# Layer weight loads split into sixteen transfers, issued one per attention slot on the sync queue, with one completion semaphore per layer

A Trainium2 kernel in raw Bass, reviewed for correctness before it was run.

## The reference

~~~python
import numpy as np
import jax
import jax.numpy as jnp
def _softmax(x, axis=-1):
    return jax.nn.softmax(x, axis=axis)
def _gelu(x):
    return jax.nn.gelu(x, approximate=True)
def _silu(x):
    return jax.nn.silu(x)
def _sigmoid(x):
    return jax.nn.sigmoid(x)
def _layernorm(x, axis=-1, eps=1e-05):
    m = jnp.mean(x, axis=axis, keepdims=True)
    v = jnp.var(x, axis=axis, keepdims=True)
    return (x - m) / jnp.sqrt(v + eps)
def _scatter_add(tgt, idx, src, axis=0):
    return tgt.at[idx].add(src)
def _segment_sum(src, seg, n):
    return jax.ops.segment_sum(src, seg, n)
kernel_name = 'mk_cond_seq_d2_seqx_r8_4e81e3'
def setup_inputs(seed: int=0):
    np.random.seed(seed)
    _w = jnp.asarray
    def _rec_inputs():
        import jax
        import jax.numpy as jnp
        _rk = jax.random.key(seed)
        x = 1.648e-05 + 1 * jax.random.normal(jax.random.fold_in(_rk, 1), (2, 512, 144), jnp.float32)
        _lenS = 512 - jax.random.randint(jax.random.fold_in(_rk, 7), (2,), 0, max(1, 512 // 4) + 1, jnp.int32)
        _lenS2 = 512 - jax.random.randint(jax.random.fold_in(_rk, 8), (2,), 0, max(1, 512 // 4) + 1, jnp.int32)
        cond_1152 = 0.00914911 + 1.00357 * jax.random.normal(jax.random.fold_in(_rk, 11), (2, 144), jnp.float32)
        return (x, cond_1152)
    x, cond_1152 = _rec_inputs()
    def _L0_cond_setup():
        import jax, jax.numpy as jnp
        import numpy as np
        NUM_HEADS = 16
        NUM_EXPERTS = 4
        TOP_K = 2
        LN_EPS = 1e-06
        def _ln(h):
            mu = jnp.mean(h, axis=-1, keepdims=True)
            var = jnp.var(h, axis=-1, keepdims=True)
            return (h - mu) * jax.lax.rsqrt(var + LN_EPS)
        def _modulate(h, shift, scale):
            return h * (1.0 + scale[:, None, :]) + shift[:, None, :]
        key = jax.random.key(seed)
        ks = jax.random.split(key, 12)
        B, N, C = (8, 128, 144)
        H = 4 * C
        E = NUM_EXPERTS
        s = 0.02
        return {'x': jax.random.normal(ks[0], (B, N, C), jnp.float32), 'c': jax.random.normal(ks[1], (B, C), jnp.float32), 'w_adaln': jax.random.normal(ks[2], (C, 6 * C), jnp.float32) * s, 'b_adaln': jnp.zeros((6 * C,), jnp.float32), 'w_qkv': jax.random.normal(ks[3], (C, 3 * C), jnp.float32) * s, 'b_qkv': jnp.zeros((3 * C,), jnp.float32), 'w_proj': jax.random.normal(ks[4], (C, C), jnp.float32) * s, 'b_proj': jnp.zeros((C,), jnp.float32), 'w_gate': jax.random.normal(ks[5], (C, E), jnp.float32) * s, 'w1': jax.random.normal(ks[6], (E, C, H), jnp.float32) * s, 'b1': jnp.zeros((E, H), jnp.float32), 'w2': jax.random.normal(ks[7], (E, H, C), jnp.float32) * s, 'b2': jnp.zeros((E, C), jnp.float32)}
    _L0_cond_all = _L0_cond_setup()
    _L0_cond_in = {k: v for k, v in _L0_cond_all.items() if k in ('w_adaln', 'b_adaln', 'w_qkv', 'b_qkv', 'w_proj', 'b_proj', 'w_gate', 'w1', 'b1', 'w2', 'b2')}
    del _L0_cond_all
    def _L1_cond_setup():
        import jax, jax.numpy as jnp
        import numpy as np
        B, N, D = (8, 128, 144)
        H = 16
        HD = D // H
        HID = 4 * D
        EPS = 1e-06
        def _ln(x):
            mu = jnp.mean(x, axis=-1, keepdims=True)
            var = jnp.mean(jnp.square(x - mu), axis=-1, keepdims=True)
            return (x - mu) * jax.lax.rsqrt(var + EPS)
        def _modulate(x, shift, scale):
            return x * (1.0 + scale[:, None, :]) + shift[:, None, :]
        def _attn(x, w_qkv, b_qkv, w_proj, b_proj):
            b, n, d = x.shape
            qkv = (x @ w_qkv + b_qkv).reshape(b, n, 3, H, HD)
            q = qkv[:, :, 0].transpose(0, 2, 1, 3)
            k = qkv[:, :, 1].transpose(0, 2, 1, 3)
            v = qkv[:, :, 2].transpose(0, 2, 1, 3)
            scores = jnp.einsum('bhnd,bhmd->bhnm', q, k) * HD ** (-0.5)
            attn = jax.nn.softmax(scores, axis=-1)
            out = jnp.einsum('bhnm,bhmd->bhnd', attn, v)
            out = out.transpose(0, 2, 1, 3).reshape(b, n, d)
            return out @ w_proj + b_proj
        key = jax.random.key(seed)
        ks = jax.random.split(key, 12)
        s = 0.02
        return {'x': jax.random.normal(ks[0], (B, N, D), jnp.float32), 't_emb': jax.random.normal(ks[1], (B, D), jnp.float32), 'w_qkv': jax.random.normal(ks[2], (D, 3 * D), jnp.float32) * s, 'b_qkv': jax.random.normal(ks[3], (3 * D,), jnp.float32) * s, 'w_proj': jax.random.normal(ks[4], (D, D), jnp.float32) * s, 'b_proj': jax.random.normal(ks[5], (D,), jnp.float32) * s, 'w_fc1': jax.random.normal(ks[6], (D, HID), jnp.float32) * s, 'b_fc1': jax.random.normal(ks[7], (HID,), jnp.float32) * s, 'w_fc2': jax.random.normal(ks[8], (HID, D), jnp.float32) * s, 'b_fc2': jax.random.normal(ks[9], (D,), jnp.float32) * s, 'w_ada': jax.random.normal(ks[10], (D, 6 * D), jnp.float32) * s, 'b_ada': jax.random.normal(ks[11], (6 * D,), jnp.float32) * s}
    _L1_cond_all = _L1_cond_setup()
    _L1_cond_in = {k: v for k, v in _L1_cond_all.items() if k in ('w_qkv', 'b_qkv', 'w_proj', 'b_proj', 'w_fc1', 'b_fc1', 'w_fc2', 'b_fc2', 'w_ada', 'b_ada')}
    del _L1_cond_all
    return {'x': x, 'cond_1152': cond_1152, 'L0_cond_w_adaln': _L0_cond_in['w_adaln'], 'L0_cond_b_adaln': _L0_cond_in['b_adaln'], 'L0_cond_w_qkv': _L0_cond_in['w_qkv'], 'L0_cond_b_qkv': _L0_cond_in['b_qkv'], 'L0_cond_w_proj': _L0_cond_in['w_proj'], 'L0_cond_b_proj': _L0_cond_in['b_proj'], 'L0_cond_w_gate': _L0_cond_in['w_gate'], 'L0_cond_w1': _L0_cond_in['w1'], 'L0_cond_b1': _L0_cond_in['b1'], 'L0_cond_w2': _L0_cond_in['w2'], 'L0_cond_b2': _L0_cond_in['b2'], 'L1_cond_w_qkv': _L1_cond_in['w_qkv'], 'L1_cond_b_qkv': _L1_cond_in['b_qkv'], 'L1_cond_w_proj': _L1_cond_in['w_proj'], 'L1_cond_b_proj': _L1_cond_in['b_proj'], 'L1_cond_w_fc1': _L1_cond_in['w_fc1'], 'L1_cond_b_fc1': _L1_cond_in['b_fc1'], 'L1_cond_w_fc2': _L1_cond_in['w_fc2'], 'L1_cond_b_fc2': _L1_cond_in['b_fc2'], 'L1_cond_w_ada': _L1_cond_in['w_ada'], 'L1_cond_b_ada': _L1_cond_in['b_ada']}
def reference(x, cond_1152, L0_cond_w_adaln, L0_cond_b_adaln, L0_cond_w_qkv, L0_cond_b_qkv, L0_cond_w_proj, L0_cond_b_proj, L0_cond_w_gate, L0_cond_w1, L0_cond_b1, L0_cond_w2, L0_cond_b2, L1_cond_w_qkv, L1_cond_b_qkv, L1_cond_w_proj, L1_cond_b_proj, L1_cond_w_fc1, L1_cond_b_fc1, L1_cond_w_fc2, L1_cond_b_fc2, L1_cond_w_ada, L1_cond_b_ada):
    import jax
    import jax.numpy as jnp
    def _L0_cond_ref(x, c, w_adaln, b_adaln, w_qkv, b_qkv, w_proj, b_proj, w_gate, w1, b1, w2, b2):
        import jax, jax.numpy as jnp
        import numpy as np
        NUM_HEADS = 16
        NUM_EXPERTS = 4
        TOP_K = 2
        LN_EPS = 1e-06
        def _ln(h):
            mu = jnp.mean(h, axis=-1, keepdims=True)
            var = jnp.var(h, axis=-1, keepdims=True)
            return (h - mu) * jax.lax.rsqrt(var + LN_EPS)
        def _modulate(h, shift, scale):
            return h * (1.0 + scale[:, None, :]) + shift[:, None, :]
        B, N, C = x.shape
        nh = NUM_HEADS
        hd = C // nh
        mod = jax.nn.silu(c) @ w_adaln + b_adaln
        sh_msa, sc_msa, g_msa, sh_mlp, sc_mlp, g_mlp = jnp.split(mod, 6, axis=-1)
        h = _modulate(_ln(x), sh_msa, sc_msa)
        qkv = (h @ w_qkv + b_qkv).reshape(B, N, 3, nh, hd).transpose(2, 0, 3, 1, 4)
        q, k, v = (qkv[0], qkv[1], qkv[2])
        attn = jax.nn.softmax(jnp.einsum('bhqd,bhkd->bhqk', q, k) * hd ** (-0.5), axis=-1)
        o = jnp.einsum('bhqk,bhkd->bhqd', attn, v).transpose(0, 2, 1, 3).reshape(B, N, C)
        o = o @ w_proj + b_proj
        x = x + g_msa[:, None, :] * o
        xn = _modulate(_ln(x), sh_mlp, sc_mlp)
        xf = xn.reshape(-1, C)
        gate_logits = xf @ w_gate
        topk_logits, topk_idx = jax.lax.top_k(gate_logits, TOP_K)
        gates = jax.nn.softmax(topk_logits, axis=-1)
        cw = jnp.sum(jax.nn.one_hot(topk_idx, NUM_EXPERTS, dtype=xf.dtype) * gates[..., None], axis=1)
        hmid = jax.nn.gelu(jnp.einsum('tc,ech->eth', xf, w1) + b1[:, None, :], approximate=True)
        eo = jnp.einsum('eth,ehc->etc', hmid, w2) + b2[:, None, :]
        moe = jnp.einsum('te,etc->tc', cw, eo).reshape(B, N, C)
        return x + g_mlp[:, None, :] * moe
    def _L1_cond_ref(x, t_emb, w_qkv, b_qkv, w_proj, b_proj, w_fc1, b_fc1, w_fc2, b_fc2, w_ada, b_ada):
        import jax, jax.numpy as jnp
        import numpy as np
        B, N, D = (8, 128, 144)
        H = 16
        HD = D // H
        HID = 4 * D
        EPS = 1e-06
        def _ln(x):
            mu = jnp.mean(x, axis=-1, keepdims=True)
            var = jnp.mean(jnp.square(x - mu), axis=-1, keepdims=True)
            return (x - mu) * jax.lax.rsqrt(var + EPS)
        def _modulate(x, shift, scale):
            return x * (1.0 + scale[:, None, :]) + shift[:, None, :]
        def _attn(x, w_qkv, b_qkv, w_proj, b_proj):
            b, n, d = x.shape
            qkv = (x @ w_qkv + b_qkv).reshape(b, n, 3, H, HD)
            q = qkv[:, :, 0].transpose(0, 2, 1, 3)
            k = qkv[:, :, 1].transpose(0, 2, 1, 3)
            v = qkv[:, :, 2].transpose(0, 2, 1, 3)
            scores = jnp.einsum('bhnd,bhmd->bhnm', q, k) * HD ** (-0.5)
            attn = jax.nn.softmax(scores, axis=-1)
            out = jnp.einsum('bhnm,bhmd->bhnd', attn, v)
            out = out.transpose(0, 2, 1, 3).reshape(b, n, d)
            return out @ w_proj + b_proj
        ada = jax.nn.silu(t_emb) @ w_ada + b_ada
        shift_a, scale_a, gate_a, shift_f, scale_f, gate_f = jnp.split(ada, 6, axis=-1)
        x = x + gate_a[:, None, :] * _attn(_modulate(_ln(x), shift_a, scale_a), w_qkv, b_qkv, w_proj, b_proj)
        h = _modulate(_ln(x), shift_f, scale_f)
        h = jax.nn.gelu(h @ w_fc1 + b_fc1, approximate=True) @ w_fc2 + b_fc2
        return x + gate_f[:, None, :] * h
    x = _L0_cond_ref(x, cond_1152, L0_cond_w_adaln, L0_cond_b_adaln, L0_cond_w_qkv, L0_cond_b_qkv, L0_cond_w_proj, L0_cond_b_proj, L0_cond_w_gate, L0_cond_w1, L0_cond_b1, L0_cond_w2, L0_cond_b2)
    x = _L1_cond_ref(x, cond_1152, L1_cond_w_qkv, L1_cond_b_qkv, L1_cond_w_proj, L1_cond_b_proj, L1_cond_w_fc1, L1_cond_b_fc1, L1_cond_w_fc2, L1_cond_b_fc2, L1_cond_w_ada, L1_cond_b_ada)
    return x
_drawn_inputs = setup_inputs
def setup_inputs(seed=0):
    import zlib
    import numpy as np
    out = dict(_drawn_inputs(seed))
    spreads = {'L0_cond_b_adaln': (0.0, 0.543),
     'L0_cond_b_qkv': (0.0, 0.8),
     'L0_cond_b_proj': (0.0, 0.436),
     'L0_cond_b1': (0.0, 0.8),
     'L0_cond_b2': (0.0, 0.707)}
    factors = {'cond_1152': 2.848,
     'L0_cond_w_adaln': 3.024,
     'L0_cond_w_qkv': 8.0,
     'L0_cond_w_proj': 8.0,
     'L0_cond_w_gate': 5.685,
     'L0_cond_w1': 7.248,
     'L0_cond_w2': 6.61,
     'L1_cond_w_qkv': 8.0,
     'L1_cond_b_qkv': 8.0,
     'L1_cond_w_proj': 8.0,
     'L1_cond_b_proj': 57.674,
     'L1_cond_w_fc1': 6.724,
     'L1_cond_b_fc1': 26.282,
     'L1_cond_w_fc2': 6.51,
     'L1_cond_b_fc2': 63.759,
     'L1_cond_w_ada': 5.663,
     'L1_cond_b_ada': 8.0}
    for name, (base, spread) in spreads.items():
        noise = np.random.default_rng([zlib.crc32(name.encode()), seed]).standard_normal(out[name].shape)
        drawn = base * np.exp(spread * noise) if base else spread * noise
        out[name] = jnp.asarray(drawn.astype(out[name].dtype))
    for name, factor in factors.items():
        out[name] = (out[name] * factor).astype(out[name].dtype)
    return out
~~~

## The kernel before

This version passed the check below.

Parts that the change does not touch are left out, as marked.

~~~python
from contextlib import ExitStack
import concourse.bass as bass
from concourse import mybir
F32 = mybir.dt.float32
BF16 = mybir.dt.bfloat16
I32 = mybir.dt.int32
ALU = mybir.AluOpType
ACT = mybir.ActivationFunctionType
AX = mybir.AxisListType
P = 128
B, N, C = 2, 512, 144
NT = N // P
NH, HD = 16, 9
CR = C - P
E, HID = 4, 4 * C
CH = E * HID // P
E2 = E // 2
CHH = CH // 2
CH1 = -(-HID // P)
L = 2
EPS = 1e-6
SCALE = HD ** -0.5
PARTS = 3
PAIRS = PARTS * PARTS * HD
MROW = 96
MPARTS = 2
SROWS = MROW + MPARTS
G = 4
HG = NH // G
UNIT_LEAD = 7
OW = 32
STACK = {0: ((0, 2), (16, 1), (32, 0)), 1: ((49, 1), (65, 0)), 2: ((82, 0),)}
BIAS_ROWS = (48, 81, 98)
ROWS = 99
MASK1, MASK2 = 49, 82
WCOLS = {}
_at = 0
for _name, _n in (("qkv0", 3 * C), ("proj0", C), ("gate", E), ("w1", E * HID),
                  ("qkv1", 3 * C), ("proj1", C), ("fc1", HID)):
    WCOLS[_name] = (_at, _n)
    _at += _n
WN = _at
def schedule():
    s = [("ada", 0, 0), ("lnstat",), ("ln", 0, 0), ("ada", 0, 1), ("ada", 0, 2), ("turn", 0, 0, "a"), ("ln", 0, 1),
         ("qkv", 0, 0), ("turn", 0, 1, "a"), ("qkv", 0, 1), ("ada", 1, 0), ("ada", 1, 1), ("ada", 1, 2)]
    s += [("max", 0, u) for u in range(UNIT_LEAD)]
    for l in range(L):
        n0 = B * l
# ... lines 49 to 55 left out
        for g in range(B * HG):
            for k in range(NT):
                s += [("slot", n0, g, k)] + after.get((g, k), [])
        s += [("tail", n0, 0)]
        if l == 0:
            s += [("fc1", 0, 0, 0, 5), ("tail", n0, 1), ("tail", n0, 2), ("osplit", l, 1), ("fc1", 0, 0, 5, CHH),
                  ("turn", l, 1, "a"), ("fc2", 0, 0, 0), ("proj", l, 1), ("ln", l, 3), ("fc2", 0, 0, 1),
                  ("fc1", 0, 1, 0, CHH), ("turn", l, 1, "b"), ("fc2", 0, 1, 0), ("gate", 1), ("fc2", 0, 1, 1),
                  ("ln", 1, 0), ("fc1", 1, 0, 0, CHH), ("turn", 1, 0, "a"), ("fc2", 1, 0, 0), ("qkv", 1, 0),
                  ("fc2", 1, 0, 1)]
            s += [("fc1", 1, 1, 0, 6), ("max", B, 0), ("fc1", 1, 1, 6, CHH), ("max", B, 1), ("fc2", 1, 1, 0),
                  ("max", B, 2), ("max", B, 3), ("fc2", 1, 1, 1), ("ln", 1, 1), ("max", B, 4), ("max", B, 5),
                  ("max", B, 6)]
        else:
            s += [("mlp1", 0), ("tail", n0, 1), ("tail", n0, 2), ("osplit", l, 1), ("turn", l, 1, "a"),
                  ("proj", l, 1), ("ln", l, 3), ("mlp2", 0), ("turn", l, 1, "b"), ("mlp1", 1), ("mlp2", 1)]
    return s
SCHED = schedule()
def unit_of(stage):
    u = stage[2] if stage[0] == "max" else NT * stage[2] + stage[3] + UNIT_LEAD if stage[0] == "slot" else None
    return u if u is not None and u < B * NH else None
def turns_pair(stage):
    if stage[0] not in ("max", "slot"):
        return None
    u = stage[2] if stage[0] == "max" else NT * stage[2] + stage[3] + UNIT_LEAD
    return (NH * stage[1] + u) // 2 - 1 if u % 2 == 0 and 2 <= u <= B * NH else None
def finishes(stage):
    if stage[0] == "slot" and stage[2]:
        return stage[2] - 1, stage[3]
    if stage[0] == "tail":
        return B * HG - 1, stage[2]
    return None, None
def banks_used(stage):
    kind, s, t = stage[0], 0, 0
    if kind == "ada":
        t = B if stage[1:] == (0, 0) else 1
    elif kind == "turn":
# ... lines 93 to 105 left out
    elif kind == "mlp2":
        s = NT
    if kind == "slot":
        t += G
    u = unit_of(stage)
# ... lines 111 to 117 left out
S_AT, T_AT = [0], [0]
for _stage in SCHED:
    _s, _t = banks_used(_stage)
    S_AT.append(S_AT[-1] + _s)
    T_AT.append(T_AT[-1] + _t)
WHERE = {}
for _i, _stage in enumerate(SCHED):
    WHERE[_stage] = _i
PAIR_STAGE = [i for i, stage in enumerate(SCHED) if turns_pair(stage) is not None]
# ... lines 127 to 134 left out
BACK_STAGE = [i for i, stage in enumerate(SCHED) if finishes(stage)[1] == 2]
# ... lines 136 to 147 left out
def build(nc, t, out):
    ctx = ExitStack()
    with ctx:
        def sb(name, shape, dt=F32):
            return ctx.enter_context(nc.sbuf_tensor(name, shape, dt))
        def sem(name):
            return ctx.enter_context(nc.semaphore(name))
        banks = [ctx.enter_context(nc.psum_tensor(f"bank{i}", [P, 512], F32)) for i in range(8)]
        S_BANKS, T_BANKS, O_BANKS = banks[0:3], banks[3:6], banks[6:8]
        NS, NTB = len(S_BANKS), len(T_BANKS)
        qk_dram = nc.dram_tensor("qk_parts", (B * L, 2, PARTS, HD * NH, N), BF16, kind="Internal").ap()
        mod_dram = nc.dram_tensor("modulation", (L, 3, B, 2, C), F32, kind="Internal").ap()
# ... lines 160 to 206 left out
        qkf, qkp = [], []
        for place in (prob, prob, prob, big):
            qkf.append(place[:, 0:3 * N].rearrange("p (c n) -> p c n", c=3))
            qkp.append(place[:, 3 * N:3 * N + 9 * N // 2].bitcast(BF16)
                       .rearrange("p (c i n) -> p c i n", c=3, i=PARTS))
        stats = sb("stats", [P, B, NT, 6])
# ... lines 213 to 215 left out
        nw = sb("nw", [P, B, 2, NT])
        lg = sb("lg", [P, NT, E])
        cmp = sb("cmp", [P, 2, NT, E, E])
        rank = sb("rank", [P, NT, E])
        gmax = sb("gmax", [P, NT])
        gex = sb("gex", [P, NT, E])
        gsum = sb("gsum", [P, NT])
        cw = [sb(f"cw{b}", [P, NT, E]) for b in range(B)]
        y = sb("y", [P, NT, C])
        attn = sb("attn", [P, NT, C])
        mod_row = {(l, part): place[0:B, 2 * half:2 * half + 2, :]
                   for l, part, place, half in ((0, 1, y, 0), (0, 2, y, 1), (1, 0, attn, 0), (1, 1, attn, 1),
                                                (1, 2, oN[1], 0))}
        ld_x = [sem(f"ld_x{b}") for b in range(B)]
        ld_c = sem("ld_c")
        ld_ada = [sem(f"ld_ada{l}") for l in range(L)]
        ld_qkv = sem("ld_qkv")
        ld_raw = [sem("ld_raw0"), sem("ld_raw1")]
        ld_w = sem("ld_w")
        c_ready = sem("c_ready")
        buf_ready = sem("buf_ready")
        s_full, s_free = sem("s_full"), sem("s_free")
        t_full, t_free = sem("t_full"), sem("t_free")
        silu_exp = sem("silu_exp")
        silu_done = sem("silu_done")
        mod_out = sem("mod_out")
        mod_in = [[sem(f"mod_in{l}{part}") for part in range(3)] for l in range(L)]
        w_split = sem("w_split")
        w_ready = sem("w_ready")
        pool_step = sem("pool_step")
        nat_ready = sem("nat_ready")
        qk_split = sem("qk_split")
        qk_out = [sem(f"qk_out{n}") for n in range(B * L)]
        qk_in = [sem(f"qk_in{n}") for n in range(B * L)]
        m_first = sem("m_first")
        m_split = sem("m_split")
        m_in = [sem(f"m_in{i}") for i in range(4)]
# ... lines 253 to 256 left out
        gate_exp = sem("gate_exp")
        cw_ready = sem("cw_ready")
        dve_step = sem("dve_step")
        stored = sem("stored")
        block = ctx.enter_context(nc.Block())
        @block.sync
        def _(sp):
            def row(v):
                return v.rearrange("(a n) -> a n", a=1)
            names = (("L0_cond_w_adaln", "L0_cond_b_adaln"), ("L1_cond_w_ada", "L1_cond_b_ada"))
            for b in range(B):
                sp.dma_start(x[:, b], t["x"][b].rearrange("(t p) c -> p t c", p=P)).then_inc(ld_x[b], 16)
            for l, (w, bias) in enumerate(names):
                sp.dma_start(wada[l], t[w][0:P]).then_inc(ld_ada[l], 16)
                sp.dma_start(wadar[l][0:CR], t[w][P:C]).then_inc(ld_ada[l], 16)
                sp.dma_start(wadar[l][CR:CR + 1], row(t[bias])).then_inc(ld_ada[l], 16)
                if l == 0:
                    sp.dma_start(wqkv[0][:, :], t["L0_cond_w_qkv"][0:P]).then_inc(ld_qkv, 16)
            def load_weights():
                for l in range(L):
                    for part in range(l == 0, 3):
                        sp.wait_ge(mod_in[l][part], 16)
                sp.dma_start(wproj[0][:, :], t["L0_cond_w_proj"][0:P]).then_inc(ld_w, 16)
                sp.dma_start(wgate[:, :], t["L0_cond_w_gate"][0:P]).then_inc(ld_w, 16)
                sp.dma_start(w1[:, :].rearrange("c (e h) -> c e h", e=E),
                             t["L0_cond_w1"][:, 0:P, :].rearrange("e c h -> c e h")).then_inc(ld_w, 16)
                w2f = t["L0_cond_w2"].rearrange("e h c -> (e h) c")
                sp.dma_start(w2[:, :].rearrange("p (k c) -> p k c", c=C),
                             w2f.rearrange("(k p) c -> p k c", p=P)).then_inc(ld_w, 16)
                sp.dma_start(wqkv[1][:, :], t["L1_cond_w_qkv"][0:P]).then_inc(ld_w, 16)
                sp.dma_start(wproj[1][:, :], t["L1_cond_w_proj"][0:P]).then_inc(ld_w, 16)
                sp.dma_start(wfc1[:, :], t["L1_cond_w_fc1"][0:P]).then_inc(ld_w, 16)
                full = HID // P
                sp.dma_start(wfc2[:, 0:full, :],
                             t["L1_cond_w_fc2"][0:full * P].rearrange("(k p) c -> p k c", p=P)).then_inc(ld_w, 16)
                sp.dma_start(wfc2[0:HID - full * P, full, :], t["L1_cond_w_fc2"][full * P:HID]).then_inc(ld_w, 16)
                sp.dma_start(b2bc[:, :, :], t["L0_cond_b2"].partition_broadcast(P)).then_inc(ld_w, 16)
                sp.dma_start(bfc2[:, :], t["L1_cond_b_fc2"].partition_broadcast(P)).then_inc(ld_w, 16)
            for i, stage in enumerate(SCHED):
                if stage[0] == "qkv":
                    _, l, b = stage
                    n = B * l + b
                    parts = qk_dram[n]
                    main = (HD - 1) * NH
                    for c, w, r, rows, lo in ((0, 0, 0, main, 0), (1, 1, 0, main, 0),
                                              (2, 0, 0, NH, main), (2, 1, NH, NH, main)):
                        sp.wait_ge(qk_split, 3 * n + c + 1)
                        sp.dma_start(parts[w, :, lo:lo + rows, :].rearrange("i r n -> r i n"),
                                     qkp[n][r:r + rows, c, :, :]).then_inc(qk_out[n], 16)
                    sp.wait_ge(qk_out[n], 4 * 16)
                    if n < B:
                        sp.wait_ge(buf_ready, n + 1)
                    else:
                        sp.wait_ge(t_full, scores_ended(n - B))
                    src = parts[1].rearrange("j (d h) n -> (j d) (h n)", h=NH)
                    sp.dma_start(Ks[b][0:PAIRS, :, :],
                                 src.unsqueeze(0).to_broadcast([PARTS, PARTS * HD, NH * N])).then_inc(qk_in[n], 16)
                    for i_ in range(PARTS):
                        r = HD * PARTS * i_
                        src = parts[0, i_].rearrange("(d h) n -> d (h n)", h=NH)
                        sp.dma_start(Qs[b][r:r + HD * PARTS, :, :],
                                     src.unsqueeze(0).to_broadcast([PARTS, HD, NH * N])).then_inc(qk_in[n], 16)
                if stage[0] == "ada" and stage[1:] != (0, 0):
                    _, l, part = stage
                    sp.wait_ge(t_free, T_AT[i + 1])
                    sp.dma_start(mod_dram[l, part], mod_row[l, part]).then_inc(mod_out, 16)
                    sp.wait_ge(mod_out, 16 * (3 * l + part))
                    sp.dma_start(mod[l][:, :, 2 * part:2 * part + 2, :],
                                 mod_dram[l, part].partition_broadcast(P)).then_inc(mod_in[l][part], 16)
                if stage == ("ada", 1, 2):
                    load_weights()
                pair = turns_pair(stage)
                if pair is not None:
                    n, h = 2 * pair // NH, 2 * pair % NH
                    sp.wait_ge(t_free, T_AT[i + 1])
                    if n < B:
                        sp.wait_ge(buf_ready, n + 1)
                    else:
                        sp.wait_ge(t_full, scores_ended(n - B))
                    sp.dma_start(Qs[n % B][MROW:SROWS, h:h + 2, :], mT[:, pair % 2, :]).then_inc(m_in[pair % 4], 16)
        @block.gpsimd
        def _(pool):
            G_ = nc.gpsimd
            sources = {"qkv0": ("L0_cond_w_qkv", "L0_cond_b_qkv"), "proj0": ("L0_cond_w_proj", "L0_cond_b_proj"),
                       "gate": ("L0_cond_w_gate", None), "w1": ("L0_cond_w1", "L0_cond_b1"),
                       "qkv1": ("L1_cond_w_qkv", "L1_cond_b_qkv"), "proj1": ("L1_cond_w_proj", "L1_cond_b_proj"),
                       "fc1": ("L1_cond_w_fc1", "L1_cond_b_fc1")}
            def load_raw(name):
                done = ld_raw[name != "qkv0"]
                w, bias = sources[name]
                a, n = WCOLS[name]
                for rows in STACK.values():
                    lo, k = rows[0][0], len(rows)
                    if name == "w1":
                        for e in range(E):
                            src = t[w][e, P:C, :].unsqueeze(0).to_broadcast([k, CR, HID])
                            pool.dma_start(wraw[lo:lo + k * CR, a + e * HID:a + (e + 1) * HID], src).then_inc(done, 16)
                    else:
                        src = t[w][P:C, :].unsqueeze(0).to_broadcast([k, CR, n])
                        pool.dma_start(wraw[lo:lo + k * CR, a:a + n], src).then_inc(done, 16)
                for r in BIAS_ROWS:
                    if bias is not None:
                        src = t[bias].rearrange("e h -> (e h)") if name == "w1" else t[bias]
                        pool.dma_start(wraw[r:r + 1, a:a + n], src.rearrange("(o n) -> o n", o=1)).then_inc(done, 16)
            step = [0]
# ... lines 362 to 408 left out
        def _(dve):
            V = nc.vector
            step = [0]
            def link(ins):
                step[0] += 1
                ins.then_inc(dve_step, 1)
                dve.wait_ge(dve_step, step[0])
            def take(at):
                dve.wait_ge(s_full, at + 1)
                return S_BANKS[at % NS]
            turn_stages = [i for i, stage in enumerate(SCHED) if stage[0] == "turn"]
            prepared = [0]
            def natural_free():
                if prepared[0]:
                    dve.wait_ge(t_full, T_AT[turn_stages[prepared[0] - 1] + 1])
                prepared[0] += 1
            def split_stack(src):
# ... lines 426 to 472 left out
            def advance():
                while waiting:
                    gen, last = waiting[0]
                    if last is not None:
                        dve.wait_ge(dve_step, last)
                    ins = next(gen, None)
                    if ins is not None:
# ... lines 480 to 487 left out
            def run(gen):
                finish()
                waiting.append((gen, None))
                finish()
            def split_max_first(pair, s_at):
                if pair >= 2:
                    dve.wait_ge(t_full, pair_turned(pair - 2))
                dve.wait_ge(s_free, s_at)
                V.tensor_copy(mpart[:, pair % 2, 0, :], nmax[:, pair % 2, :]).then_inc(m_first, 1)
            def split_max_second(pair):
                dve.wait_ge(m_first, pair + 1)
                V.tensor_tensor(mpart[:, pair % 2, 1, :], nmax[:, pair % 2, :], mpart[:, pair % 2, 0, :],
                                ALU.subtract).then_inc(m_split, 1)
# ... lines 501 to 506 left out
            for i, stage in enumerate(SCHED):
                kind, s_at = stage[0], S_AT[i]
                if kind == "ada":
                    if stage[1:] == (0, 0):
                        dve.wait_ge(silu_exp, 2)
                        V.tensor_scalar(ex[:, :], ex[:, :], 1.0, None, ALU.add)
                        link(V.tensor_scalar(exr[:, :], exr[:, :], 1.0, None, ALU.add))
# ... lines 514 to 521 left out
                elif kind == "lnstat":
                    for b in range(B):
                        dve.wait_ge(ld_x[b], 16)
                    run(norm_stats(slice(0, B)))
                elif kind == "ln":
                    _, l, which = stage
                    b = which % B
                    if l == 0 and which < B:
                        dve.wait_ge(t_free, T_AT[WHERE[("ada", 0, 0)] + 1])
                    else:
                        for part in range(3):
                            if l or part:
                                dve.wait_ge(mod_in[l][part], 16)
                        waiting.append((norm_stats(slice(b, b + 1)), None))
                    waiting.append((norm_apply(l, b, 3 * (which // B), 3 * (which // B) + 1), None))
                elif kind == "turn":
                    finish()
                    if prepared[0] == 1:
                        dve.wait_ge(ld_qkv, 16)
                        dve.wait_ge(w_split, 1)
                        heads_innermost(0)
                elif kind == "qkv":
# ... lines 544 to 548 left out
                    for part in range(PARTS):
                        for c, rows in ((0, P), (1, P), (2, 2 * NH)):
                            if part == 0:
                                dve.wait_ge(t_free, T_AT[i] + c + 1)
                                ins = V.tensor_tensor(f[0:rows, c, :], f[0:rows, c, :], q[0:rows, c, 0, :], ALU.subtract)
                            else:
                                dve.wait_ge(dve_step, made[c])
                                if part == 1:
                                    ins = V.tensor_copy(q[0:rows, c, 1, :], f[0:rows, c, :])
                                else:
# ... lines 559 to 569 left out
                elif kind == "proj":
                    _, l, b = stage
                    dve.wait_ge(mod_in[l][1], 16)
                    for k in range(NT // 2):
                        bank = take(s_at + k)
                        V.tensor_tensor(attn[:, 2 * k:2 * k + 2, :], bank[:, 0:2 * C].rearrange("p (t c) -> p t c", t=2),
                                        gate_rows(l, b, 2, 2), ALU.mult).then_inc(s_free, 1)
                    dve.wait_ge(s_free, s_at + NT // 2)
                    link(V.tensor_tensor(x[:, b], x[:, b], attn[:, :, :], ALU.add))
                elif kind == "gate":
                    b = stage[1]
                    bank = take(s_at)
                    V.tensor_copy(lg[:, :, :], bank[:, 0:NT * E].rearrange("p (t e) -> p t e", e=E)).then_inc(s_free, 1)
                    dve.wait_ge(s_free, s_at + 1)
                    me = lg[:, :, :].unsqueeze(3).to_broadcast([P, NT, E, E])
                    other = lg[:, :, :].unsqueeze(2).to_broadcast([P, NT, E, E])
                    V.tensor_tensor(cmp[:, 0], other, me, ALU.is_gt)
                    V.tensor_tensor(cmp[:, 1], other, me, ALU.is_equal)
                    link(V.tensor_reduce(gmax[:, :], lg[:, :, :], AX.X, ALU.max))
                    V.tensor_tensor(lg[:, :, :], lg[:, :, :], gmax[:, :].unsqueeze(2).to_broadcast([P, NT, E]),
                                    ALU.subtract).then_inc(logit_ready, 1)
                    early = before[:, :, :].unsqueeze(1).to_broadcast([P, NT, E, E])
                    link(V.tensor_tensor(cmp[:, 1], cmp[:, 1], early, ALU.mult))
                    link(V.tensor_tensor(cmp[:, 0], cmp[:, 0], cmp[:, 1], ALU.add))
                    link(V.tensor_reduce(rank[:, :, :], cmp[:, 0], AX.X, ALU.add))
                    dve.wait_ge(gate_exp, b + 1)
                    link(V.scalar_tensor_tensor(gex[:, :, :], rank[:, :, :], 2.0, gex[:, :, :], ALU.is_lt, ALU.mult))
                    link(V.tensor_reduce(gsum[:, :], gex[:, :, :], AX.X, ALU.add))
                    link(V.reciprocal(gsum[:, :], gsum[:, :]))
                    V.tensor_tensor(cw[b][:, :, :], gex[:, :, :], gsum[:, :].unsqueeze(2).to_broadcast([P, NT, E]),
                                    ALU.mult).then_inc(cw_ready, 1)
                elif stage == ("fc1", 0, 1, 0, CHH):
                    dve.wait_ge(ld_w, 16 * 11)
                    dve.wait_ge(w_split, 4)
                    heads_innermost(1)
                elif kind == "fc2":
                    _, b, half, e2 = stage
                    if half == 0 and e2 == 0:
                        dve.wait_ge(cw_ready, b + 1)
                        dve.wait_ge(ld_w, 16 * 11)
                        finish()
                        for e in range(E):
                            for k in range(NT):
                                if e == 0:
                                    ins = V.tensor_scalar(y[:, k, :], b2bc[:, 0, :], cw[b][:, k, 0:1], None, ALU.mult)
                                else:
                                    ins = V.scalar_tensor_tensor(y[:, k, :], b2bc[:, e, :], cw[b][:, k, e:e + 1],
                                                                 y[:, k, :], ALU.mult, ALU.add)
                            link(ins)
                    e = E2 * half + e2
                    dve.wait_ge(s_free, s_at)
                    for k in range(NT):
                        bank = take(s_at + k)
                        V.scalar_tensor_tensor(y[:, k, :], bank[:, 0:C], cw[b][:, k, e:e + 1], y[:, k, :],
                                               ALU.mult, ALU.add).then_inc(s_free, 1)
                        advance()
                    dve.wait_ge(s_free, S_AT[i + 1])
                    if half and e2:
                        link(V.tensor_tensor(y[:, :, :], y[:, :, :], gate_rows(0, b, 5, NT), ALU.mult))
                        link(V.tensor_tensor(x[:, b], x[:, b], y[:, :, :], ALU.add))
                elif kind == "mlp2":
                    b = stage[1]
                    if b:
                        dve.wait_ge(x_ready, b)
                    for k in range(NT):
                        bank = take(s_at + k)
                        V.tensor_tensor(y[:, k, :], bank[:, 0:C], bfc2[:, :], ALU.add).then_inc(s_free, 1)
                        advance()
                    dve.wait_ge(s_free, S_AT[i + 1])
                    link(V.tensor_tensor(y[:, :, :], y[:, :, :], gate_rows(1, b, 5, NT), ALU.mult))
                    V.tensor_tensor(x[:, b], x[:, b], y[:, :, :], ALU.add).then_inc(x_ready, 1)
                u = unit_of(stage)
                if u is not None:
                    pair, odd = (NH * stage[1] + u) // 2, u % 2
                    half = pair % 2
                    for k in range(NT):
                        bank = take(s_at + k)
                        V.tensor_reduce(nmax[:, half, odd * NT + k:odd * NT + k + 1], bank[:, :], AX.X, ALU.max,
                                        negate=True).then_inc(s_free, 1)
                        if k == 0 and not odd and u:
                            split_max_first(pair - 1, s_at)
                        elif k == 1 and not odd and u:
                            split_max_second(pair - 1)
                        else:
                            advance()
                if turns_pair(stage) is not None and u is None:
                    split_max_first(turns_pair(stage), s_at)
                    split_max_second(turns_pair(stage))
                g, k = finishes(stage)
                if k == 2:
# ... lines 660 to 664 left out
                    V.tensor_tensor(dst, o[:, :, :, 0:HD], rec[:, :, :].unsqueeze(3).to_broadcast([P, NT, G, HD]),
                                    ALU.mult).then_inc(s_free, 1)
                    dve.wait_ge(s_free, at + 1)
        @block.scalar
        def _(act):
            A = nc.scalar
# ... lines 671 to 780 left out
        def _(pe):
            M = nc.tensor
            turns = [0]
            from_attention = set()
            def fill_s(at):
                if at >= NS:
                    pe.wait_ge(s_free, at - NS + 1)
                return S_BANKS[at % NS]
            def fill_t(at):
                if at >= NTB:
                    pe.wait_ge(t_free, at - NTB + 1)
                return T_BANKS[at % NTB]
            def stacked(name, lo, hi):
                a, _ = WCOLS[name]
                return wstk[:, a + lo:a + hi]
            def second(n0, g, k):
                gn = HG * n0 + g
                b, h0 = g // HG, G * (g % HG)
                if k == 0 and gn >= 2:
                    pe.wait_ge(o_copied, gn - 1)
                pe.wait_ge(t_free, T_AT[WHERE[("slot", n0, g, k)]] + G)
                for j in range(G):
                    ins = M.matmul(O_BANKS[gn % 2][OW * j:OW * (j + 1), :], Va[b][:, k, h0 + j, :],
                                   probs[:, k % 2, j, :], start=(k == 0), stop=(k == NT - 1), skip_group_check=True)
                ins.then_inc(p_used, 1)
            for i, stage in enumerate(SCHED):
                kind, s_at, t_at = stage[0], S_AT[i], T_AT[i]
                if kind == "ada":
                    _, l, part = stage
                    pe.wait_ge(silu_done, 1)
                    pe.wait_ge(ld_ada[l], 48)
                    cols = slice(2 * C * part, 2 * C * (part + 1))
                    outs = [(P, siluB[:, b, :], siluBr[:, b, :]) for b in range(B)]
                    if stage[1:] != (0, 0):
# ... lines 815 to 820 left out
                elif kind == "turn":
                    _, l, b, buf = stage
                    turns[0] += 1
                    if turns[0] == 1:
                        pe.wait_ge(c_ready, 1)
                    pe.wait_ge(nat_ready, turns[0])
                    src = oN[b] if (l, b, buf) in from_attention else hN
                    from_attention.add((l, b, "a"))
                    bank = fill_t(t_at)
                    for k in range(NT):
                        ins = M.transpose(bank[:, k * P:(k + 1) * P], src[:, k, 0:P], ident[:, :])
                    ins.then_inc(t_full, 1)
                    view = fill_t(t_at + 1)[0:ROWS, 0:N // 2].bitcast(BF16)
                    for k in range(NT):
                        ins = M.transpose(view[:, k * P:(k + 1) * P], stN[:, k, 0:ROWS], identb[:, :])
                    ins.then_inc(t_full, 1)
                elif kind == "qkv":
                    _, l, b = stage
                    h, s = hT["a"][b], hS["a"][b]
                    pe.wait_ge(t_free, t_at)
                    pe.wait_ge(w_ready, 1 + l)
                    pe.wait_ge(*((ld_qkv, 16) if l == 0 else (ld_w, 16 * 11)))
                    name = f"qkv{l}"
                    for c, lo, cols in ((0, 0, P), (1, P, P), (2, 2 * P, 2 * NH)):
                        bank = fill_t(t_at + c)
                        M.matmul(bank[0:cols, :], wqk[l][:, lo:lo + cols], h[:, :], start=True, stop=False)
                        M.matmul(bank[0:cols, :], wqk_stk[l][:, lo:lo + cols], s[:, :],
                                 start=False, stop=True).then_inc(t_full, 1)
                    for k2 in range(NT // 2):
                        bank = fill_t(t_at + 3 + k2)
                        for k in range(2):
                            at = slice((2 * k2 + k) * P, (2 * k2 + k + 1) * P)
                            M.matmul(bank[:, k * C:(k + 1) * C], h[:, at], wqkv[l][:, 2 * C:3 * C],
                                     start=True, stop=False)
                            ins = M.matmul(bank[:, k * C:(k + 1) * C], s[:, at], stacked(name, 2 * C, 3 * C),
                                           start=False, stop=True)
                        ins.then_inc(t_full, 1)
                elif kind == "proj":
                    _, l, b = stage
                    h, s = hT["a"][b], hS["a"][b]
                    pe.wait_ge(t_free, t_at)
                    pe.wait_ge(w_split, 2 if l == 0 else 4)
                    pe.wait_ge(ld_w, 16 * 11)
                    for k2 in range(NT // 2):
                        bank = fill_s(s_at + k2)
                        for k in range(2):
                            at = slice((2 * k2 + k) * P, (2 * k2 + k + 1) * P)
                            M.matmul(bank[:, k * C:(k + 1) * C], h[:, at], wproj[l][:, :], start=True, stop=False)
                            ins = M.matmul(bank[:, k * C:(k + 1) * C], s[:, at], stacked(f"proj{l}", 0, C),
                                           start=False, stop=True)
                        ins.then_inc(s_full, 1)
                elif kind == "gate":
                    b = stage[1]
                    h, s = hT["b"][b], hS["b"][b]
                    pe.wait_ge(t_free, t_at)
                    bank = fill_s(s_at)
                    for k in range(NT):
                        at = slice(k * P, (k + 1) * P)
                        M.matmul(bank[:, k * E:(k + 1) * E], h[:, at], wgate[:, :], start=True, stop=False)
                        ins = M.matmul(bank[:, k * E:(k + 1) * E], s[:, at], stacked("gate", 0, E),
                                       start=False, stop=True)
                    ins.then_inc(s_full, 1)
                elif kind in ("fc1", "mlp1"):
                    b = stage[1]
                    h, s = hT["b"][b], hS["b"][b]
                    name, w, base = ("w1", w1, CHH * stage[2]) if kind == "fc1" else ("fc1", wfc1, 0)
                    first, last = stage[3:5] if kind == "fc1" else (0, CH1)
                    pe.wait_ge(w_split, 3 if kind == "fc1" else 4)
                    pe.wait_ge(t_free, T_AT[WHERE[("turn", 0 if kind == "fc1" else 1, b, "b")] + 1])
                    for c in range(first, last):
                        rows = P if kind == "fc1" else min(P, HID - c * P)
                        lo = (base + c) * P
                        bank = fill_t(t_at + c - first)
# ... lines 894 to 896 left out
                elif kind in ("fc2", "mlp2"):
                    b = stage[1]
                    made = max(j for j in range(i) if SCHED[j][0] == ("fc1" if kind == "fc2" else "mlp1"))
                    pe.wait_ge(t_free, T_AT[made + 1])
                    for e in [stage[3]] if kind == "fc2" else [0]:
                        for k in range(NT):
# ... lines 903 to 905 left out
                            else:
                                parts = [(c, 0, min(P, HID - c * P)) for c in range(CH1)]
                            for c, lo, hi in parts:
                                if kind == "fc2":
                                    chunk = CHH * stage[2] + c
                                    w = w2[lo:hi, chunk * C:(chunk + 1) * C]
                                else:
                                    w = wfc2[lo:hi, c, :]
# ... lines 914 to 917 left out
                for k4 in range(NT):
                    if u is not None:
                        n, h_ = stage[1] + u // NH, u % NH
                        b = n % B
                        if k4 == 0 and h_ == 0:
                            pe.wait_ge(qk_in[n], 16 * (1 + PARTS))
                        bank = fill_s(s_at + k4)
                        M.matmul(bank[:, :], Qs[b][0:MROW, h_, k4 * P:(k4 + 1) * P], Ks[b][0:MROW, h_, :],
                                 start=True, stop=True).then_inc(s_full, 1)
                    if kind == "slot":
                        _, n0, g, k = stage
                        b, h0 = g // HG, G * (g % HG)
                        if k == 0 and k4 % 2 == 0:
                            pair = (NH * n0 + G * g + k4) // 2
                            pe.wait_ge(m_in[pair % 4], 16 * (pair // 4 + 1))
                        bank = fill_t(t_at + k4)
                        M.matmul(bank[:, :], Ks[b][0:SROWS, h0 + k4, k * P:(k + 1) * P], Qs[b][0:SROWS, h0 + k4, :],
# ... lines 935 to 940 left out
                if pair is not None:
                    pe.wait_ge(m_split, pair + 1)
                    view = fill_t(T_AT[i + 1] - 1)[0:MPARTS * 2 * NT, 0:P // 2].bitcast(BF16)
                    M.transpose(view, mpart[:, pair % 2, :, :].rearrange("p i k -> p (i k)"), identb[:, :])\
                        .then_inc(t_full, 1)
                g, k = finishes(stage)
                if k == 2:
                    gn = HG * stage[1] + g
                    pe.wait_ge(o_copied, gn + 1)
                    bank = fill_s(S_AT[i + 1] - 1)
                    for q in range(NT):
                        ins = M.transpose(bank[:, q * P:(q + 1) * P], oT[:, gn % 2, q * P:(q + 1) * P], ident[:, :])
                    ins.then_inc(s_full, 1)
def kernel(**inputs):
# ... lines 955 to 960 left out
    for name, value in inputs.items():
        a = _np.ascontiguousarray(value)
        arrays[f"in_{name}_dram"] = a
        args[name] = nc.dram_tensor(f"in_{name}_dram", a.shape, _mybir.dt.from_np(a.dtype),
                                    kind="ExternalInput").ap()
    out = nc.dram_tensor("out_0_dram", (B, N, C), F32, kind="ExternalOutput").ap()
# ... lines 967 to 970 left out
~~~

## The change

The bulk weight loads used to be issued in one burst after the last modulation stage, ahead of the small transfers that feed the first attention units. This version cuts them into sixteen pieces, ten for layer 0 and six for layer 1, and issues one piece at each of the first sixteen attention slots. Each layer gets its own completion semaphore, so layer 0's projection no longer waits for layer 1's weights. The wait for all modulation rows moves to the last `max` stage before the slots.

~~~diff
--- before.py
+++ after.py
@@ -70,8 +70,9 @@
             s += [("mlp1", 0), ("tail", n0, 1), ("tail", n0, 2), ("osplit", l, 1), ("turn", l, 1, "a"),
                   ("proj", l, 1), ("ln", l, 3), ("mlp2", 0), ("turn", l, 1, "b"), ("mlp1", 1), ("mlp2", 1)]
     return s
 SCHED = schedule()
+LATE0, LATE1 = 10, 6
 def unit_of(stage):
     u = stage[2] if stage[0] == "max" else NT * stage[2] + stage[3] + UNIT_LEAD if stage[0] == "slot" else None
     return u if u is not None and u < B * NH else None
 def turns_pair(stage):
@@ -230,9 +231,9 @@
         ld_c = sem("ld_c")
         ld_ada = [sem(f"ld_ada{l}") for l in range(L)]
         ld_qkv = sem("ld_qkv")
         ld_raw = [sem("ld_raw0"), sem("ld_raw1")]
-        ld_w = sem("ld_w")
+        ld_w = [sem(f"ld_w{l}") for l in range(L)]
         c_ready = sem("c_ready")
         buf_ready = sem("buf_ready")
         s_full, s_free = sem("s_full"), sem("s_free")
         t_full, t_free = sem("t_full"), sem("t_free")
@@ -271,28 +272,23 @@
                 sp.dma_start(wadar[l][0:CR], t[w][P:C]).then_inc(ld_ada[l], 16)
                 sp.dma_start(wadar[l][CR:CR + 1], row(t[bias])).then_inc(ld_ada[l], 16)
                 if l == 0:
                     sp.dma_start(wqkv[0][:, :], t["L0_cond_w_qkv"][0:P]).then_inc(ld_qkv, 16)
-            def load_weights():
-                for l in range(L):
-                    for part in range(l == 0, 3):
-                        sp.wait_ge(mod_in[l][part], 16)
-                sp.dma_start(wproj[0][:, :], t["L0_cond_w_proj"][0:P]).then_inc(ld_w, 16)
-                sp.dma_start(wgate[:, :], t["L0_cond_w_gate"][0:P]).then_inc(ld_w, 16)
-                sp.dma_start(w1[:, :].rearrange("c (e h) -> c e h", e=E),
-                             t["L0_cond_w1"][:, 0:P, :].rearrange("e c h -> c e h")).then_inc(ld_w, 16)
-                w2f = t["L0_cond_w2"].rearrange("e h c -> (e h) c")
-                sp.dma_start(w2[:, :].rearrange("p (k c) -> p k c", c=C),
-                             w2f.rearrange("(k p) c -> p k c", p=P)).then_inc(ld_w, 16)
-                sp.dma_start(wqkv[1][:, :], t["L1_cond_w_qkv"][0:P]).then_inc(ld_w, 16)
-                sp.dma_start(wproj[1][:, :], t["L1_cond_w_proj"][0:P]).then_inc(ld_w, 16)
-                sp.dma_start(wfc1[:, :], t["L1_cond_w_fc1"][0:P]).then_inc(ld_w, 16)
-                full = HID // P
-                sp.dma_start(wfc2[:, 0:full, :],
-                             t["L1_cond_w_fc2"][0:full * P].rearrange("(k p) c -> p k c", p=P)).then_inc(ld_w, 16)
-                sp.dma_start(wfc2[0:HID - full * P, full, :], t["L1_cond_w_fc2"][full * P:HID]).then_inc(ld_w, 16)
-                sp.dma_start(b2bc[:, :, :], t["L0_cond_b2"].partition_broadcast(P)).then_inc(ld_w, 16)
-                sp.dma_start(bfc2[:, :], t["L1_cond_b_fc2"].partition_broadcast(P)).then_inc(ld_w, 16)
+            w2f = t["L0_cond_w2"].rearrange("e h c -> (e h) c").rearrange("(k p) c -> p k c", p=P)
+            full = HID // P
+            late = [(0, wproj[0][:, :], t["L0_cond_w_proj"][0:P]), (0, wgate[:, :], t["L0_cond_w_gate"][0:P])]
+            late += [(0, w1[:, e * HID:(e + 1) * HID], t["L0_cond_w1"][e, 0:P, :]) for e in range(E)]
+            for k in range(0, CH, CH // 3):
+                late.append((0, w2[:, k * C:(k + CH // 3) * C].rearrange("p (k c) -> p k c", c=C),
+                             w2f[:, k:k + CH // 3, :]))
+            late += [(0, b2bc[:, :, :], t["L0_cond_b2"].partition_broadcast(P)),
+                     (1, wqkv[1][:, :], t["L1_cond_w_qkv"][0:P]),
+                     (1, wproj[1][:, :], t["L1_cond_w_proj"][0:P]),
+                     (1, wfc1[:, :], t["L1_cond_w_fc1"][0:P]),
+                     (1, wfc2[:, 0:full, :], t["L1_cond_w_fc2"][0:full * P].rearrange("(k p) c -> p k c", p=P)),
+                     (1, wfc2[0:HID - full * P, full, :], t["L1_cond_w_fc2"][full * P:HID]),
+                     (1, bfc2[:, :], t["L1_cond_b_fc2"].partition_broadcast(P))]
+            assert len(late) == LATE0 + LATE1
             for i, stage in enumerate(SCHED):
                 if stage[0] == "qkv":
                     _, l, b = stage
                     n = B * l + b
@@ -322,10 +318,15 @@
                     sp.dma_start(mod_dram[l, part], mod_row[l, part]).then_inc(mod_out, 16)
                     sp.wait_ge(mod_out, 16 * (3 * l + part))
                     sp.dma_start(mod[l][:, :, 2 * part:2 * part + 2, :],
                                  mod_dram[l, part].partition_broadcast(P)).then_inc(mod_in[l][part], 16)
-                if stage == ("ada", 1, 2):
-                    load_weights()
+                if stage == ("max", 0, UNIT_LEAD - 1):
+                    for l in range(L):
+                        for part in range(l == 0, 3):
+                            sp.wait_ge(mod_in[l][part], 16)
+                if stage[0] == "slot" and late:
+                    l, place, source = late.pop(0)
+                    sp.dma_start(place, source).then_inc(ld_w[l], 16)
                 pair = turns_pair(stage)
                 if pair is not None:
                     n, h = 2 * pair // NH, 2 * pair % NH
                     sp.wait_ge(t_free, T_AT[i + 1])
@@ -598,16 +599,16 @@
                     link(V.reciprocal(gsum[:, :], gsum[:, :]))
                     V.tensor_tensor(cw[b][:, :, :], gex[:, :, :], gsum[:, :].unsqueeze(2).to_broadcast([P, NT, E]),
                                     ALU.mult).then_inc(cw_ready, 1)
                 elif stage == ("fc1", 0, 1, 0, CHH):
-                    dve.wait_ge(ld_w, 16 * 11)
+                    dve.wait_ge(ld_w[1], 16 * LATE1)
                     dve.wait_ge(w_split, 4)
                     heads_innermost(1)
                 elif kind == "fc2":
                     _, b, half, e2 = stage
                     if half == 0 and e2 == 0:
                         dve.wait_ge(cw_ready, b + 1)
-                        dve.wait_ge(ld_w, 16 * 11)
+                        dve.wait_ge(ld_w[0], 16 * LATE0)
                         finish()
                         for e in range(E):
                             for k in range(NT):
                                 if e == 0:
@@ -838,9 +839,9 @@
                     _, l, b = stage
                     h, s = hT["a"][b], hS["a"][b]
                     pe.wait_ge(t_free, t_at)
                     pe.wait_ge(w_ready, 1 + l)
-                    pe.wait_ge(*((ld_qkv, 16) if l == 0 else (ld_w, 16 * 11)))
+                    pe.wait_ge(*((ld_qkv, 16) if l == 0 else (ld_w[1], 16 * LATE1)))
                     name = f"qkv{l}"
                     for c, lo, cols in ((0, 0, P), (1, P, P), (2, 2 * P, 2 * NH)):
                         bank = fill_t(t_at + c)
                         M.matmul(bank[0:cols, :], wqk[l][:, lo:lo + cols], h[:, :], start=True, stop=False)
@@ -859,9 +860,9 @@
                     _, l, b = stage
                     h, s = hT["a"][b], hS["a"][b]
                     pe.wait_ge(t_free, t_at)
                     pe.wait_ge(w_split, 2 if l == 0 else 4)
-                    pe.wait_ge(ld_w, 16 * 11)
+                    pe.wait_ge(ld_w[l], 16 * (LATE1 if l else LATE0))
                     for k2 in range(NT // 2):
                         bank = fill_s(s_at + k2)
                         for k in range(2):
                             at = slice((2 * k2 + k) * P, (2 * k2 + k + 1) * P)
~~~

## The check

The check is the build for the chip, then a run in the instruction-level simulator with its race detector on. The run must end, and the outputs must be finite and agree with the reference within bounds. The ways it can end:

A. it passes
B. a data race: two accesses to the same memory (SBUF, PSUM or DRAM) that nothing orders, a PSUM bank conflict among them
C. a semaphore race: a wait that different increments can meet, or an increment or clear that is not ordered with a wait and can change what the wait sees
D. deadlock or hang: instructions wait on each other for ever, whether the build finds the cycle, the simulator stops, or the run times out
E. NaN or inf turns up in an output or on the way
F. wrong values: finite, but they differ from the reference by more than the check allows
G. a read of memory that was never written or still holds another tile's data, or an access out of bounds
H. the build refuses the kernel: no space, an operand or instruction that the hardware rules do not allow, or a check of the builder such as low-precision accumulation
I. the chip stops the program with an error

## The review, before the run

**Counts.** `CH` is 4·576/128 = 18, so `range(0, CH, CH // 3)` gives k = 0, 6, 12, which is three `w2` pieces. Layer 0 has 2 + 4 + 3 + 1 = 10 entries and layer 1 has 6, matching `LATE0, LATE1 = 10, 6` and the assert. Waits are for 160 on `ld_w[0]` and 96 on `ld_w[1]`, each the full total. No wait sits at a partial sum that different transfers could meet. The Trainium skill's DMA page says only the full increment proves that data landed, and these waits respect it.

**Are all pieces issued?** Layer 0 has B·HG·NT = 32 slots, so all sixteen pop at slots 0 to 15. `late` is then empty and layer 1's slots skip the branch.

**Deadlock.** Batch 0's last group finishes at slot (4, 2), index 18, so `("proj", 0, 0)` comes after that. To issue the last piece at slot 15, SP must pass pair waits only up to slot 13. `t_free` there depends on earlier stages. The pop precedes slot 15's own pair wait. The moved `mod_in` waits depend only on transfers already issued at the `ada` stages. `("max", 0, 6)` is in `SCHED` and precedes every slot.

**Readers against the split semaphore.**
- `wproj[0]`: PE waits `ld_w[l]` in `proj`. `wgate`, `w1` and `w2` have no wait of their own in the visible `gate`, `fc1` and `fc2` code, but PE runs them after `proj(0, 0)`, which waited for all ten.
- `b2bc`: DVE waits `ld_w[0]` at 160 in the first `fc2` of each batch.
- `wqkv[1]`: DVE waits `ld_w[1]` before `heads_innermost(1)`, and PE waits it in `qkv` for layer 1.
- `wproj[1]`, `wfc1`, `wfc2`: PE passed `ld_w[1]` at `qkv(1, 0)`, and waits again in `proj`.
- `bfc2`: read in `mlp2` on DVE, which passed `ld_w[1]` at `("fc1", 0, 1, 0, CHH)`.

**Reused memory under the destinations.** The old burst waited for every `mod_in`, which proves that the `ada` matmuls and bank copies are over. The new pieces follow the same waits and more SP program order, so earlier users of shared bytes stay ordered. Anything using those bytes between the old and new issue points would already have destroyed the weights before the change.

**Lost transitive ordering, the least trusted place.** The burst also put every `m_in` transfer behind the `mod_in` waits. Now pairs 0 and 1, issued at `max` 2 and 4, go out before them. Pair 2 is still behind, because the wait block precedes the pair block at `max` 6. PE waits for pair 2 at slot (1, 0), so only group 0 lacks that order.

The memory at stake is `y`, `attn` and `oN[1]`, which hold `mod_row`:
- `attn` is first overwritten in `proj(0, 0)`. DVE waits only `mod_in[0][1]` directly, but takes a bank that PE filled after `ld_w[0]`, whose transfers were issued after all `mod_in` waits.
- `oN[1]` is first written by attention when group 4 finishes at slot (5, 2), after pair 2's wait.
- `y` is first rebuilt in `fc2`, after `ln(0, 2)` waited for `mod_in[0][1]` and `mod_in[0][2]`.

No visible write to these three falls in group 0.

**Shapes and names.** `w1[:, e * HID:(e + 1) * HID]` is [128, 576], as is `t["L0_cond_w1"][e, 0:P, :]`. Each `w2` piece is [128, 6, 144] on both sides, and 0:18 is covered. The `wfc2` tail is still 64 rows. Popping rebinds `l`, but the pair block does not use it and later branches unpack it afresh. The rebinding is harmless.

**Numerics and PSUM.** Bytes, dtypes, matmul groups and bank counts do not change.

**Left to trust.** The omitted ACT and Pool code is unseen. A leftover scalar use of `ld_w` there would fail at build, since it is now a list. The visible Pool work uses `ld_raw`.

Chances: A 90%, B 3%, C 1%, D 2%, E 0.5%, F 1%, G 1%, H 1%, I 0.5%.

Forecast: A

## The result

The version passed the check.

## Why

The version passed. What follows reads the printed code for the reasons; no run with a part left out is shown, so the consequence of each slip below is not run.

**Totals.** `CH` is 18, so the `w2` loop yields three pieces. Layer 0 has 2 + 4 + 3 + 1 = 10 transfers and layer 1 has 6. `assert len(late) == LATE0 + LATE1` fixes the sum, and a count of the list entries confirms the split. Each transfer adds 16, so waits for 160 on `ld_w[0]` and 96 on `ld_w[1]` are full totals. Had one shared `ld_w` stayed, with `proj` waiting for 160 of 256, layer 1's increments could have met that wait while a layer 0 piece was still in flight.

**Issue before need.** The pops run at slots 0 to 15 of layer 0. Batch 0's last attention group finishes at slot (4, 2), which is index 18, and `("proj", 0, 0)` needs that result. To reach the last pop, SP passes pair waits only up to slot 13, and `sp.wait_ge(t_free, T_AT[i + 1])` there depends on stages up to that slot. If a layer 0 piece stood at a slot after that `proj`, SP could be held at a pair wait whose `t_free` count needs PE work behind the `proj`, while PE waited in `proj` for the piece. That would be a deadlock.

**Readers without their own wait.** In the printed code `wgate`, `w1` and `w2` have none. They rely on PE program order after `pe.wait_ge(ld_w[l], 16 * (LATE1 if l else LATE0))` in layer 0's `proj`. `b2bc` comes under DVE's `dve.wait_ge(ld_w[0], 16 * LATE0)`. `wfc1` and `wfc2` follow PE's layer 1 wait in `qkv`. `bfc2` follows DVE's wait at `("fc1", 0, 1, 0, CHH)`. Moving `wgate` into the second group without a new wait would have left the layer 0 gate reading it unordered.

**Destinations.** Before its first transfer the old burst waited for every `mod_in` that the printed code increments; `mod_in[0][0]` is skipped, since no printed transfer increments it. The same loop now stands at `("max", 0, UNIT_LEAD - 1)`, ahead of every slot in SP's order. So earlier users of those bytes that the old waits covered are still covered.

**The order that got weaker.** Pairs 0 and 1 are sent at `max` 2 and 4, now ahead of the `mod_in` waits. Pair 2 is sent at `max` 6, behind them, because the wait block precedes the pair block. PE waits for pair 2 at slot (1, 0).
- The `mod_in` waits prove that the broadcasts into `mod[l]` have landed. DVE waits for `mod_in` itself in `ln` and `proj`, ahead of the printed uses of those rows.
- `y`, `attn` and `oN[1]` hold the rows that are copied to `mod_dram`. `sp.wait_ge(mod_out, 16 * (3 * l + part))` still follows each copy at its `ada` stage, so pairs 0 and 1 go out after those reads have ended.
- The later waits named in the review also stand: slot (1, 0) before `oN[1]`, `ld_w[0]` before `attn`, and `ln` before `y`.

So a write to any of the three that follows PE's `m_in` wait for pair 0 is still ordered after the copies out of them.

**Not settled.** Lines 49 to 55, with the placement of `proj`, and lines 160 to 206, with most allocations, are left out. The position of `proj` is inferred from its data, and aliasing under the weight tiles is covered by the pass, not by a printed line. Whether the change saves time is not shown.

## On a chip

The pass does not show how sixteen weight transfers interleave on the chip with the small `m_in` transfers, nor whether the new issue points save time. The Trainium skill's DMA page says DMAs share the same 16 engines and that only the full semaphore count means the data landed; the code waits for full counts, so completion order should not affect correctness, but no chip run is shown.

## The review in hindsight

The forecast was right. A sound step was to treat the removed burst as a hidden fence and ask what it had ordered besides the weights: "Now pairs 0 and 1, issued at `max` 2 and 4, go out before them. Pair 2 is still behind". The review then took `y`, `attn` and `oN[1]` in turn and found a later wait for each. It overlooked that SP's `mod_out` waits, which stayed ahead of the `max` stages, already order the reads of those rows before pairs 0 and 1; what the `mod_in` waits prove is the landing of the broadcasts into `mod`. The conclusion is unaffected.

The deadlock point was also closed by numbers: pops at indices 0 to 15 against the end of batch 0's attention at index 18, with pair waits needed only up to slot 13.

The statement that `proj(0, 0)` comes after index 18 rests on its need for batch 0's attention, since the schedule lines that place it are left out. The conclusion holds, but the review does not say that this is an inference. It does say that the omitted ACT and Pool code was unseen.

## What to carry to other kernels

When a block of DMAs and the waits in front of it move, list everything that followed those waits in the issuing engine's order, not only the DMAs that moved, and find a remaining wait for each reused buffer. When a completion semaphore is split, recount every group and follow each reader that has no wait of its own back to one on the right semaphore. Wait for the full total of a semaphore that several DMAs in flight share, since a partial total can be met by the wrong ones. When transfers are spread over later stages, check that each one can be issued without first passing a wait that depends on its consumer.
